# Thinner and longer spread of the unsplit fp32 groups in the layer-1 phase, with a re-timed epilogue schedule on three engines

A Trainium2 kernel in raw Bass, reviewed for correctness before it was run.

## The reference

~~~python
import numpy as np
import jax
import jax.numpy as jnp
def _softmax(x, axis=-1):
    return jax.nn.softmax(x, axis=axis)
def _gelu(x):
    return jax.nn.gelu(x, approximate=True)
def _silu(x):
    return jax.nn.silu(x)
def _sigmoid(x):
    return jax.nn.sigmoid(x)
def _layernorm(x, axis=-1, eps=1e-05):
    m = jnp.mean(x, axis=axis, keepdims=True)
    v = jnp.var(x, axis=axis, keepdims=True)
    return (x - m) / jnp.sqrt(v + eps)
def _scatter_add(tgt, idx, src, axis=0):
    return tgt.at[idx].add(src)
def _segment_sum(src, seg, n):
    return jax.ops.segment_sum(src, seg, n)
kernel_name = 'mk_adj_resnorm_d2_adj_r2_3b35c4'
def setup_inputs(seed: int=0):
    np.random.seed(seed)
    _w = jnp.asarray
    def _rec_inputs():
        import jax
        import jax.numpy as jnp
        _gk = jax.random.key(seed)
        x = -6.503e-05 + 0.07158 * jax.random.normal(jax.random.fold_in(_gk, 1), (8192, 128), jnp.float32)
        _a = jax.random.bernoulli(jax.random.fold_in(_gk, 2), 0.000244141, (8192, 8192))
        _a = jnp.logical_or(_a, jnp.eye(8192, dtype=bool))
        _af = _a.astype(jnp.float32)
        _af = _af / jnp.maximum(_af.sum(-1, keepdims=True), 1.0)
        adj = _af
        return (x, adj)
    x, adj = _rec_inputs()
    def _L0_gnn_setup():
        import jax, jax.numpy as jnp
        import numpy as np
        EPS = 1e-05
        MIN_NORM = 1e-15
        def _norm(x):
            return jnp.maximum(jnp.linalg.norm(x, axis=-1, keepdims=True), MIN_NORM)
        def _artanh(x):
            return jnp.arctanh(jnp.clip(x, -1.0 + EPS, 1.0 - EPS))
        def expmap0(u):
            un = _norm(u)
            return jnp.tanh(un) * u / un
        def logmap0(y):
            yn = _norm(y)
            return _artanh(yn) * y / yn
        def mobius_matvec(W, x):
            mx = x @ W
            xn = _norm(x)
            mxn = _norm(mx)
            res = jnp.tanh(mxn / xn * _artanh(xn)) * mx / mxn
            zero = jnp.all(mx == 0.0, axis=-1, keepdims=True)
            return jnp.where(zero, 0.0, res)
        def mobius_scalar_mul(r, x):
            xn = _norm(x)
            return jnp.tanh(r * _artanh(xn)) * x / xn
        def _clamp_abs(x, eps=1e-10):
            return jnp.where(x >= 0.0, jnp.maximum(x, eps), jnp.minimum(x, -eps))
        key = jax.random.key(seed)
        k1, k2, k3 = jax.random.split(key, 3)
        N, D_IN, D_OUT = (4096, 128, 128)
        AVG_DEG = 64.0
        v = 0.1 * jax.random.normal(k1, (N, D_IN), dtype=jnp.float32)
        X = expmap0(v)
        mask = (jax.random.uniform(k2, (N, N)) < AVG_DEG / N).astype(jnp.float32)
        mask = mask + jnp.eye(N, dtype=jnp.float32)
        A_hat = mask / mask.sum(-1, keepdims=True)
        W = jax.random.uniform(k3, (D_IN, D_OUT), dtype=jnp.float32)
        return {'X': X, 'A_hat': A_hat, 'W': W}
    _L0_gnn_all = _L0_gnn_setup()
    _L0_gnn_in = {k: v for k, v in _L0_gnn_all.items() if k in ('W',)}
    del _L0_gnn_all
    def _L1_gnn_setup():
        import jax, jax.numpy as jnp
        import numpy as np
        IN_DIM = 128
        OUT_DIM = 128
        N = 8192
        key = jax.random.key(seed)
        k_x, k_adj, k_w, k_b = jax.random.split(key, 4)
        x = jax.random.normal(k_x, (N, IN_DIM), dtype=jnp.float32)
        adj = jax.random.uniform(k_adj, (N, N), dtype=jnp.float32)
        bound = 1.0 / np.sqrt(2 * IN_DIM)
        W = jax.random.uniform(k_w, (OUT_DIM, 2 * IN_DIM), dtype=jnp.float32, minval=-bound, maxval=bound)
        b = jax.random.uniform(k_b, (OUT_DIM,), dtype=jnp.float32, minval=-bound, maxval=bound)
        return {'x': x, 'adj': adj, 'W': W, 'b': b}
    _L1_gnn_all = _L1_gnn_setup()
    _L1_gnn_in = {k: v for k, v in _L1_gnn_all.items() if k in ('W', 'b')}
    del _L1_gnn_all
    return {'x': x, 'adj': adj, 'L0_gnn_W': _L0_gnn_in['W'], 'L1_gnn_W': _L1_gnn_in['W'], 'L1_gnn_b': _L1_gnn_in['b']}
def reference(x, adj, L0_gnn_W, L1_gnn_W, L1_gnn_b):
    import jax
    import jax.numpy as jnp
    def _L0_gnn_ref(X, A_hat, W):
        import jax, jax.numpy as jnp
        import numpy as np
        EPS = 1e-05
        MIN_NORM = 1e-15
        def _norm(x):
            return jnp.maximum(jnp.linalg.norm(x, axis=-1, keepdims=True), MIN_NORM)
        def _artanh(x):
            return jnp.arctanh(jnp.clip(x, -1.0 + EPS, 1.0 - EPS))
        def expmap0(u):
            un = _norm(u)
            return jnp.tanh(un) * u / un
        def logmap0(y):
            yn = _norm(y)
            return _artanh(yn) * y / yn
        def mobius_matvec(W, x):
            mx = x @ W
            xn = _norm(x)
            mxn = _norm(mx)
            res = jnp.tanh(mxn / xn * _artanh(xn)) * mx / mxn
            zero = jnp.all(mx == 0.0, axis=-1, keepdims=True)
            return jnp.where(zero, 0.0, res)
        def mobius_scalar_mul(r, x):
            xn = _norm(x)
            return jnp.tanh(r * _artanh(xn)) * x / xn
        def _clamp_abs(x, eps=1e-10):
            return jnp.where(x >= 0.0, jnp.maximum(x, eps), jnp.minimum(x, -eps))
        XW = mobius_matvec(W, X)
        sq = jnp.sum(XW * XW, axis=-1, keepdims=True)
        gamma = 2.0 / jnp.maximum(1.0 - sq, EPS)
        nominator = A_hat @ (gamma * XW)
        denominator = _clamp_abs(A_hat @ (gamma - 1.0))
        two_mean = nominator / denominator
        m = mobius_scalar_mul(0.5, two_mean)
        r = A_hat.sum(-1, keepdims=True)
        AXW = mobius_scalar_mul(r, m)
        return expmap0(jax.nn.relu(logmap0(AXW)))
    def _L1_gnn_ref(x, adj, W, b):
        import jax, jax.numpy as jnp
        import numpy as np
        IN_DIM = 128
        OUT_DIM = 128
        N = 8192
        h_N = jnp.matmul(adj, x)
        h_cat = jnp.concatenate([x, h_N], axis=-1)
        out = jnp.maximum(jnp.einsum('nd,od->no', h_cat, W) + b, 0.0)
        return out
    x = _layernorm(x + _L0_gnn_ref(x, adj, L0_gnn_W), axis=-1)
    x = _layernorm(x + _L1_gnn_ref(x, adj, L1_gnn_W, L1_gnn_b), axis=-1)
    return x
_drawn_inputs = setup_inputs
def setup_inputs(seed=0):
    import zlib
    import numpy as np
    out = dict(_drawn_inputs(seed))
    spreads = {}
    factors = {}
    for name, (base, spread) in spreads.items():
        noise = np.random.default_rng([zlib.crc32(name.encode()), seed]).standard_normal(out[name].shape)
        drawn = base * np.exp(spread * noise) if base else spread * noise
        out[name] = jnp.asarray(drawn.astype(out[name].dtype))
    for name, factor in factors.items():
        out[name] = (out[name] * factor).astype(out[name].dtype)
    return out
~~~

## The kernel before

This version passed the check below.

Parts that the change does not touch are left out, as marked.

~~~python
from contextlib import ExitStack
import numpy as np
import concourse.bass as bass
from concourse import mybir
F32 = mybir.dt.float32
F32R = mybir.dt.float32r
BF16 = mybir.dt.bfloat16
ALU = mybir.AluOpType
ACT = mybir.ActivationFunctionType
X_AXIS = mybir.AxisListType.X
P = 128
N = 8192
D = 128
BLOCK = 1024
NB = N // BLOCK
TPB = BLOCK // P
NT = N // P
GT = 2
GROUPS = TPB // GT
BANK = 512
HALVES = BLOCK // BANK
SPLIT_SLOTS = 2
PLAIN = (0, 2)
EXT = 2
QUAD = 32
QUADS = P // QUAD
EPS = 1e-5
MIN_NORM_SQ = 1e-30
DEN_EPS = 1e-10
CLIP = float(np.float32(1.0) - np.float32(EPS))
ATANH_CLIP = float(np.arctanh(np.float64(np.float32(CLIP))))
SERIES_BELOW = 0.25
SERIES = [1.0 / 15, 1.0 / 13, 1.0 / 11, 1.0 / 9, 1.0 / 7, 1.0 / 5, 1.0 / 3]
CHUNK_TILES = BANK // P
CHUNKS = NT // CHUNK_TILES
SLICES = NT // TPB
QUARTERS = 4
def build(nc, adj_t, x, x_t, w0, w1_t, bias, out):
    with ExitStack() as ctx:
        def sb(name, shape, dt=F32):
            return ctx.enter_context(nc.sbuf_tensor(name, shape, dt))
        def ps(name, shape):
            return ctx.enter_context(nc.psum_tensor(name, shape, F32))
        def sem(name):
            return ctx.enter_context(nc.semaphore(name))
        feats = sb("feats", [P, 2, NT, D])
        partial = sb("partial", [P, NB, BLOCK])
# ... lines 48 to 51 left out
        f_lo = sb("f_lo", [P, SPLIT_SLOTS, 2, GT, D], F32R)
        f_plain = sb("f_plain", [P, len(PLAIN), GT, D])
        f_ext = sb("f_ext", [P, SPLIT_SLOTS, GT, QUAD])
        extras = sb("extras", [P, NT, EXT])
# ... lines 56 to 146 left out
        def wide(stat, width=D):
            return stat.unsqueeze(2).to_broadcast([P, stat.shape[1], width])
        def fused(result, a, scalar, b, op_a, op_b):
            return nc.vector.scalar_tensor_tensor(out=result, in0=a, scalar=scalar, in1=b, op0=op_a, op1=op_b)
        def artanh(dve, steps, c, ratio_out, ratio_sem):
            num, den = ratio_out
# ... lines 153 to 180 left out
        def normalize(dve, steps, rows, mean, var, std, t1, tile):
# ... lines 182 to 186 left out
            return last
        def down(top, k):
            return k * -1 + top
        def visit_1a(i, j):
            return i * (2 * NB - 2) + j * 2
        def visit_1b(i, j):
            return i * (2 * NB - 2) + j * 2 + 2 * NB
        def visit_2a(j):
            return j * 2 + 2 * NB * NB
        def visit_2b(u, v):
            return u * (u + 1) + v * 2 + 2 * NB * (NB + 1)
        def acc_0(i):
            return (p_l0, p_misc)[i % 2]
        def acc_2(s):
            return (p_l0, p_l1)[s % 2]
        def by_rows(bank):
# ... lines 203 to 240 left out
        def _(pool):
# ... lines 242 to 274 left out
            with pool.Fori(1, NB - 1) as s:
                pool.wait_ge(x1t_ready, s + 1)
                stage_x1(down(NB - 1, s))
                store(down(NB, s), s)
            store(1, NB - 1)
            pool.wait_ge(y_stored, 16 * NB)
        @block.tensor
        def _(pe):
# ... lines 283 to 287 left out
            for c in range(CHUNKS):
# ... lines 289 to 296 left out
                mm.then_inc(mx_ready, 1)
            def products(acc, stationary, moving, start):
                for h in range(HALVES):
                    mm = pe.matmul(acc[:, h * BANK:(h + 1) * BANK], stationary,
                                   moving[:, h * BANK:(h + 1) * BANK],
                                   start=start, stop=False, skip_group_check=True)
                return mm
            def extra_products(g, first):
                for t in range(GT):
                    for h in range(HALVES):
                        rows = (t * HALVES + (h + g) % HALVES) * QUAD
                        mm = pe.matmul(p_ext[rows:rows + QUAD, h * BANK:(h + 1) * BANK], f_ext[:, g % SPLIT_SLOTS, t],
                                       raw[:, g, t, h * BANK:(h + 1) * BANK],
                                       start=first and g < HALVES, stop=False, skip_group_check=True)
                mm.then_inc(ext_taken, 1)
            def visit(n2, layer0, layer1, acc_l0=None, first0=False, first1=False, between=None, acc_l1=p_l1,
                      plain=(), row=None):
                for g in range(GROUPS):
                    if between and g in between:
                        between[g]()
                    s = g % SPLIT_SLOTS
                    group = n2 * (GROUPS // 2) + g
                    if g in plain:
                        pe.wait_ge(f_hi_ready, group + 1)
                        pe.wait_ge(raw_landed[g], n2 * 8 + 16)
                        for t in range(GT):
                            mm = products(acc_l1, f_plain[:, PLAIN.index(g), t], raw[:, g, t],
                                          first1 and g == 0 and t == 0)
                        mm.then_inc(split_slot_free, 1)
                        continue
                    pe.wait_ge(f_ready, group * 2 + 2)
                    for t in range(GT):
                        pe.wait_ge(a_lo_ready, group * GT + (t + 1))
                        start = g == 0 and t == 0
                        hi, lo = a_hi[:, s, t], a_lo[:, s, t]
                        if layer0 and t == GT - 1:
                            if g == 0 and row is not None:
                                pe.wait_ge(ext_copied, row)
                            extra_products(g, first0)
                        if layer0:
                            products(acc_l0, f_hi[:, s, 0, t], hi, first0 and start)
                            products(acc_l0, f_hi[:, s, 0, t], lo, False)
                            mm = products(acc_l0, f_lo[:, s, 0, t], hi, False)
                        if layer1:
                            products(acc_l1, f_hi[:, s, 1, t], hi, first1 and start)
                            products(acc_l1, f_hi[:, s, 1, t], lo, False)
                            mm = products(acc_l1, f_lo[:, s, 1, t], hi, False)
                    mm.then_inc(split_slot_free, 1)
            def close(acc):
                pe.matmul(acc[:, 0:1], zeros[:, 0:P], zeros[:, 0:1], start=False, stop=False,
                          skip_group_check=True).then_inc(sums_ready, 1)
            def turn_rows(i, k):
# ... lines 349 to 357 left out
            def turn(i, k):
                return {1: lambda: (turn_rows(i, k), turn_ext(i))}
            pe.wait_ge(mx_copied, CHUNKS)
            visit(0, True, False, acc_0(0), first0=True)
# ... lines 362 to 364 left out
            def rows_1(i, k):
                if k != 1 or not isinstance(i, int) or i > 1:
                    pe.wait_ge(mean_ready, i - 1)
                visit(visit_1a(i, i), True, False, acc_0(k), first0=True, between=turn(i - 1, k + 1), row=i)
                if not isinstance(i, int) or i + 1 < NB:
                    with pe.Fori(i + 1, NB) as j:
                        visit(visit_1a(i, j), True, False, acc_0(k))
                pe.wait_ge(ext_read, i)
                visit(visit_1b(i, 0), True, True, acc_0(k), first1=True)
                if not isinstance(i, int) or i > 1:
                    with pe.Fori(1, i) as j:
                        visit(visit_1b(i, j), True, True, acc_0(k))
# ... lines 377 to 381 left out
                rows_1(w * 2 + 4, 0)
            rows_1(NB - 1, 1)
            def turn_x1(s):
                pe.wait_ge(x1_staged, s + 1)
                if not isinstance(s, int) or s > 0:
                    pe.wait_ge(x1t_copied, s)
                for t in range(TPB):
                    mm = pe.transpose(p_ext[:, t * P:(t + 1) * P], x_res[:, t], ident[:])
                mm.then_inc(x1t_ready, 1)
            def linear(s):
                if isinstance(s, int) and s == 0:
                    pe.wait_ge(mean_ready, NB)
                else:
                    pe.wait_ge(linear_read, s)
                pe.wait_ge(hn_copied, s + 1)
                pe.wait_ge(x1t_copied, s + 1)
                for t in range(TPB):
                    o = by_rows(p_misc)[:, t]
                    pe.matmul(o, x1_t[:, t * P:(t + 1) * P], w1_sb[:, 0], start=True, stop=False)
                    pe.matmul(o, sums_t[:, t * P:(t + 1) * P], w1_sb[:, 1], start=False, stop=False)
                    mm = pe.matmul(o, ones_row[:], bias_sb[:], start=False, stop=True)
                mm.then_inc(linear_ready, 1)
            pe.wait_ge(mean_ready, NB - 1)
            pe.wait_ge(linear_weights_landed, 32)
            for j in range(3):
                visit(visit_2a(j), False, True, first1=j == 0, plain=PLAIN, acc_l1=acc_2(0),
                      between=turn(NB - 1, NB - 1) if j == 0 else None)
            with pe.Fori(3, NB) as j:
                visit(visit_2a(j), False, True, acc_l1=acc_2(0))
            close(acc_2(0))
            def rows_2(u, odd):
                acc = acc_2(odd + 1)
                if not isinstance(u, int) or u > 0:
                    pe.wait_ge(hn_copied, u)
                else:
                    pe.wait_ge(ext_read, NB)
                visit(visit_2b(u, 0), False, True, first1=True, acc_l1=acc, plain=PLAIN,
                      between={1: lambda: turn_x1(u), GROUPS - 1: lambda: linear(u)})
                if not isinstance(u, int) or u > 0:
                    with pe.Fori(1, u + 1) as v:
                        visit(visit_2b(u, v), False, True, acc_l1=acc)
                close(acc)
            rows_2(0, 0)
            rows_2(1, 1)
            with pe.Fori(1, (NB - 2) // 2) as w:
                rows_2(w * 2, 0)
                rows_2(w * 2 + 1, 1)
            rows_2(NB - 2, 0)
            turn_x1(NB - 1)
            linear(NB - 1)
        @block.scalar
        def _(act):
            per_slice = TPB // CHUNK_TILES
            for c in range(CHUNKS):
                act.wait_ge(mx_ready, c + 1)
                bank = banks[c % len(banks)].rearrange("p (t d) -> p t d", d=D)
                nc.scalar.activation(feats[:, 0, c * CHUNK_TILES:(c + 1) * CHUNK_TILES], bank, ACT.Copy)
                if c >= 2 * per_slice:
                    act.wait_ge(mx_sq_summed, c // per_slice - 1)
                part = c % per_slice * CHUNK_TILES
                nc.scalar.activation((big_a, big_b)[c // per_slice % 2][:, part:part + CHUNK_TILES], bank,
                                     ACT.Square).then_inc(mx_copied, 1)
            act.wait_ge(setup_norms_sq, 1)
            nc.scalar.activation(st0[:, 8:10], st0[:, 0:2], ACT.Sqrt).then_inc(setup_norms, 1)
            act.wait_ge(setup_ratio, 1)
            nc.scalar.activation(st0[:, 2], st0[:, 2], ACT.Ln).then_inc(setup_log, 1)
            act.wait_ge(setup_angle, 1)
            nc.scalar.activation(st0[:, 10], st0[:, 2], ACT.Tanh).then_inc(setup_tanh, 1)
            nc.scalar.activation(st0[:, 11], st0[:, 2], ACT.Exp, scale=-2.0).then_inc(setup_tanh, 1)
            def split(n2, j, g, layer0, layer1, x1_blocks, between, plain):
                s = g % SPLIT_SLOTS
                group = n2 * (GROUPS // 2) + g
                act.wait_ge(split_slot_free, group + 1)
                tiles = bass.ds(j * TPB + g * GT, GT)
                if layer0 and not layer1:
                    act.wait_ge(feats_ready, j + 1)
                    nc.scalar.activation(f_hi[:, s, 0], feats[:, 0, tiles], ACT.Copy).then_inc(f_hi_ready, 1)
                elif g in plain:
                    act.wait_ge(x1_ready, x1_blocks)
                    nc.scalar.activation(f_plain[:, PLAIN.index(g)], feats[:, 1, tiles], ACT.Copy)\
                        .then_inc(f_hi_ready, 1)
                elif layer1 and not layer0:
                    act.wait_ge(x1_ready, x1_blocks)
                    nc.scalar.activation(f_hi[:, s, 1], feats[:, 1, tiles], ACT.Copy).then_inc(f_hi_ready, 1)
                else:
                    act.wait_ge(x1_ready, x1_blocks)
                    nc.scalar.activation(f_hi[:, s], feats[:, :, tiles], ACT.Copy).then_inc(f_hi_ready, 1)
                if g not in plain:
                    act.wait_ge(raw_landed[g], n2 * 8 + 16)
                for t in range(GT):
                    if g not in plain:
                        nc.scalar.activation(a_hi[:, s, t], raw[:, g, t], ACT.Copy)\
                            .then_inc(a_hi_ready, 1 + GT if t == 0 and g - 1 in plain else 1)
                    if g * GT + t in between:
                        between[g * GT + t]()
            def visit(n2, j, layer0, layer1, between=None, x1_blocks=None, plain=()):
                for g in range(GROUPS):
                    split(n2, j, g, layer0, layer1, j + 1 if x1_blocks is None else x1_blocks,
                          between or {}, plain)
            def copy_l0(k):
                def copy(i):
                    act.wait_ge(sums_ready, i + 1)
                    nc.scalar.activation(ext_t[:], p_ext[:], ACT.Copy).then_inc(ext_copied, 1)
                    nc.scalar.activation(sums_t[:], acc_0(k)[:], ACT.Copy).then_inc(l0_copied, 1)
                return copy
            def table(func, result, source, source_ready, result_ready):
                return lambda i: (act.wait_ge(source_ready, i + 1),
                                  nc.scalar.activation(result, source, func).then_inc(result_ready, 1))
            square_mean = table(ACT.Square, big_b[:], big_a[:], mean_ready, mean_squared)
            root_mean = table(ACT.Sqrt, st[:, 4], st[:, 3], mean_norm_sq, mean_norm)
            log_ratio = table(ACT.Ln, st[:, 6], st[:, 6], ratio_ready, log_ready)
            root_relu = table(ACT.Sqrt, st[:, 11], st[:, 10], relu_norm_sq, relu_root)
            tanh_relu = table(ACT.Tanh, st[:, 12], st[:, 11], relu_norm, relu_tanh)
            root_var = table(ACT.Sqrt, st[:, 15], st[:, 14], var0_ready, std0_ready)
            tight = {6: square_mean, 7: root_mean, 8: log_ratio, 10: root_relu, 11: tanh_relu, 13: root_var}
            loose = {6: square_mean, 8: root_mean, 10: log_ratio, 14: root_relu, 16: tanh_relu,
                     19: root_var}
            def part(i, table, k, parity):
                return {h - k * TPB: (lambda f=f: f(i)) for h, f in {1: copy_l0(parity), **table}.items()
                        if h // TPB == k}
            with act.Fori(0, NB) as j:
                visit(visit_1a(0, j), j, True, False)
            for k in range(3):
                visit(visit_1a(1, 1 + k), 1 + k, True, False, part(0, loose, k, 0))
            with act.Fori(4, NB) as j:
                visit(visit_1a(1, j), j, True, False)
            visit(visit_1b(1, 0), 0, True, True)
            def rows_1(i, table, k):
                visit(visit_1a(i, i), i, True, False, part(i - 1, table, 0, k + 1))
                if not isinstance(i, int) or i + 1 < NB:
                    with act.Fori(i + 1, NB) as j:
                        visit(visit_1a(i, j), j, True, False)
                peeled = max(table) // TPB
                for j in range(peeled):
                    visit(visit_1b(i, j), j, True, True, part(i - 1, table, j + 1, k + 1))
                with act.Fori(peeled, i) as j:
                    visit(visit_1b(i, j), j, True, True)
            rows_1(2, tight, 0)
            with act.Fori(0, (NB - 4) // 2) as w:
                rows_1(w * 2 + 3, loose, 1)
                rows_1(w * 2 + 4, loose, 0)
            rows_1(NB - 1, loose, 1)
            def copy_x1t(s):
                act.wait_ge(x1t_ready, s + 1)
                nc.scalar.activation(x1_t[:], p_ext[:], ACT.Copy).then_inc(x1t_copied, 1)
            root_1 = table(ACT.Sqrt, st[:, 18], st[:, 17], var1_ready, std1_ready)
            relu_1 = table(ACT.Relu, big_a[:], by_rows(p_misc), linear_ready, linear_read)
            for k in range(3):
                visit(visit_2a(k), k, False, True, part(NB - 1, loose, k, NB - 1), plain=PLAIN)
            with act.Fori(3, NB) as j:
                visit(visit_2a(j), j, False, True)
            visit(visit_2b(0, 0), NB - 1, False, True, {5: lambda: copy_x1t(0)}, plain=PLAIN)
            with act.Fori(1, NB - 1) as u:
                visit(visit_2b(u, 0), NB - 1, False, True,
                      {0: lambda: relu_1(u - 1), 3: lambda: root_1(u - 1), 5: lambda: copy_x1t(u)},
                      x1_blocks=NB, plain=PLAIN)
                with act.Fori(1, u + 1) as v:
                    visit(visit_2b(u, v), down(NB - 1, v), False, True, x1_blocks=NB)
            relu_1(NB - 2)
            copy_x1t(NB - 1)
            root_1(NB - 2)
            act.wait_ge(y_ready, NB - 1)
            relu_1(NB - 1)
            root_1(NB - 1)
        @block.vector
        def _(dve):
            nc.vector.memset(f_ext[:], 0.0)
            dve.wait_ge(ident_ready, 1)
            nc.vector.tensor_reduce(add_quads[:], ident[:].rearrange("p (q c) -> p c q", q=QUADS)[:, 0:EXT],
                                    X_AXIS, ALU.add).then_inc(add_quads_ready, 1)
            setup = Steps()
            x_norm_sq, mx_norm_sq, ratio, clipped, t1, t2, scale, g1 = (st0[:, c] for c in range(8))
            x_norm, mx_norm, tanh, q = (st0[:, c] for c in range(8, 12))
            for c in range(SLICES):
                tiles = slice(c * TPB, (c + 1) * TPB)
                dve.wait_ge(x_squared, c + 1)
                nc.vector.tensor_reduce(x_norm_sq[:, tiles], (y_out, x_res)[c % 2][:], X_AXIS, ALU.add)\
                    .then_inc(x_sq_summed, 1)
                dve.wait_ge(mx_copied, (c + 1) * TPB // CHUNK_TILES)
                nc.vector.tensor_reduce(mx_norm_sq[:, tiles], (big_a, big_b)[c % 2][:], X_AXIS, ALU.add)\
                    .then_inc(mx_sq_summed, 1)
            dve.wait_ge(x_sq_summed, SLICES)
            dve.wait_ge(mx_sq_summed, SLICES)
            nc.vector.tensor_scalar(st0[:, 0:2], st0[:, 0:2], MIN_NORM_SQ, None, ALU.max).then_inc(setup_norms_sq, 1)
            dve.wait_ge(setup_norms, 1)
            refine_root(dve, setup, st0[:, 0:2], st0[:, 8:10], st0[:, 2:4])
            setup.done(dve, nc.vector.tensor_scalar(clipped, x_norm, CLIP, None, ALU.min))
            artanh(dve, setup, clipped, (ratio, t1), setup_ratio)
            setup.done(dve, nc.vector.reciprocal(g1, x_norm))
# ... lines 571 to 577 left out
            setup.done(dve, nc.vector.tensor_tensor(scale, scale, tanh, ALU.mult))
            setup.done(dve, nc.vector.tensor_scalar(t1, q, 1.0, None, ALU.add))
            setup.done(dve, nc.vector.reciprocal(t1, t1))
            setup.done(dve, fused(q, q, 4.0, t1, ALU.mult, ALU.mult))
            setup.done(dve, nc.vector.tensor_tensor(q, q, t1, ALU.mult))
            gamma = t2
            setup.done(dve, nc.vector.tensor_scalar(q, q, EPS, None, ALU.max))
            setup.done(dve, nc.vector.reciprocal(gamma, q))
            setup.done(dve, fused(scale, gamma, 2.0, scale, ALU.mult, ALU.mult))
# ... lines 587 to 591 left out
            scale_feats(0)
            def split(n2, j, g, layer0, layer1, between, plain):
                s = g % SPLIT_SLOTS
                group = n2 * (GROUPS // 2) + g
                tiles = bass.ds(j * TPB + g * GT, GT)
                if g in plain:
                    for t in range(GT):
                        if g * GT + t in between:
                            between[g * GT + t]()
                    return
                after_plain = g - 1 in plain
                dve.wait_ge(f_hi_ready, group + 1)
                which = slice(0 if layer0 else 1, 2 if layer1 else 1)
                for w in range(which.start, which.stop):
                    low = nc.vector.tensor_tensor(f_lo[:, s, w], feats[:, w, tiles],
                                                  f_hi[:, s, w].bitcast(F32), ALU.subtract)
                    if w == which.start:
                        low.then_inc(f_ready, 1 if layer0 else 4 if after_plain else 2)
                if layer0:
                    nc.vector.tensor_copy(f_ext[:, s, :, 0:EXT], extras[:, tiles]).then_inc(f_ready, 1)
                for t in range(GT):
                    dve.wait_ge(a_hi_ready, group * GT + (t + 1))
                    nc.vector.tensor_tensor(a_lo[:, s, t], raw[:, g, t], a_hi[:, s, t].bitcast(F32),
                                            ALU.subtract)\
                        .then_inc(a_lo_ready, 1 + GT if t == 0 and after_plain else 1)
                    if g * GT + t in between:
                        between[g * GT + t]()
            def visit(n2, j, layer0, layer1, between=None, plain=()):
                for g in range(GROUPS):
                    split(n2, j, g, layer0, layer1, between or {}, plain)
            def copy_partial(i, steps):
                dve.wait_ge(sums_ready, i + 1)
                if isinstance(i, int) and i == 0:
                    nc.vector.memset(partial[:, i], 0.0).then_inc(partial_copied, 1)
                else:
                    nc.vector.tensor_copy(partial[:, i], p_l1[:]).then_inc(partial_copied, 1)
            (den, weight, sign, mean_sq, norm, clipped_0, log, s1, s2, _, relu_sq, relu_root_, tanh_0, mean, var,
             std, mean_1, var_1, std_1, s3) = (st[:, c] for c in range(20))
            def read_ext(i, steps):
                dve.wait_ge(rows_ready, i + 1)
                nc.vector.tensor_copy(ext_rows[:], p_l1[:, 0:TPB * EXT].rearrange("p (t e) -> p t e", e=EXT))\
                    .then_inc(ext_read, 1)
            def two_mean(i, steps, k):
                dve.wait_ge(ext_read, i + 1)
                total = ext_rows[:, :, 0]
                steps.done(dve, nc.vector.tensor_scalar(sign, total, 0.0, None, ALU.is_ge))
                steps.done(dve, nc.vector.tensor_scalar(sign, sign, 2.0, -1.0, ALU.mult, ALU.add))
                steps.done(dve, nc.vector.tensor_tensor(den, total, sign, ALU.mult))
                steps.done(dve, fused(den, den, DEN_EPS, sign, ALU.max, ALU.mult))
                steps.done(dve, nc.vector.reciprocal(den, den))
                nc.vector.tensor_tensor(big_a[:], by_rows(acc_0(k)), wide(den), ALU.mult).then_inc(mean_ready, 1)
            def mean_length(i, steps):
                dve.wait_ge(mean_squared, i + 1)
                steps.done(dve, nc.vector.tensor_reduce(mean_sq, big_b[:], X_AXIS, ALU.add))
                nc.vector.tensor_scalar(mean_sq, mean_sq, MIN_NORM_SQ, None, ALU.max).then_inc(mean_norm_sq, 1)
            def artanh_begin(i, steps):
                dve.wait_ge(mean_norm, i + 1)
                refine_root(dve, steps, mean_sq, norm, s1)
                steps.done(dve, nc.vector.tensor_scalar(clipped_0, norm, CLIP, None, ALU.min))
                artanh(dve, steps, clipped_0, (log, s1), ratio_ready)
            def artanh_weight(i, steps):
                dve.wait_ge(log_ready, i + 1)
                artanh_end(dve, steps, clipped_0, log, s1, s2, log)
# ... lines 655 to 658 left out
                steps.done(dve, nc.vector.tensor_tensor(weight, weight, s1, ALU.mult))
            def relu_length(i, steps):
                steps.done(dve, nc.vector.tensor_tensor(big_a[:], big_a[:], wide(weight), ALU.mult))
                steps.done(dve, nc.vector.scalar_tensor_tensor(out=big_b[:], in0=big_a[:], scalar=0.0, in1=big_a[:],
                                                               op0=ALU.max, op1=ALU.mult))
                steps.done(dve, nc.vector.tensor_reduce(relu_sq, big_b[:], X_AXIS, ALU.add))
                nc.vector.tensor_scalar(relu_sq, relu_sq, MIN_NORM_SQ, None, ALU.max).then_inc(relu_norm_sq, 1)
            def relu_root_end(i, steps):
                dve.wait_ge(relu_root, i + 1)
                steps.done(dve, nc.vector.reciprocal(s1, relu_root_))
                steps.done(dve, fused(s1, s1, 0.5, relu_sq, ALU.mult, ALU.mult))
                fused(relu_root_, relu_root_, 0.5, s1, ALU.mult, ALU.add).then_inc(relu_norm, 1)
            def residual_0(i, steps):
                dve.wait_ge(relu_tanh, i + 1)
                steps.done(dve, nc.vector.reciprocal(s1, relu_root_))
                steps.done(dve, nc.vector.tensor_tensor(tanh_0, tanh_0, s1, ALU.mult))
                steps.done(dve, nc.vector.scalar_tensor_tensor(out=big_a[:], in0=big_a[:], scalar=0.0,
                                                               in1=wide(tanh_0), op0=ALU.max, op1=ALU.mult))
                dve.wait_ge(x_res_landed, 16 * i + 16)
                steps.done(dve, nc.vector.tensor_tensor(big_a[:], big_a[:], x_res[:], ALU.add))
            def moments_0(i, steps):
                moments(dve, steps, big_a[:], mean, var, var0_ready)
            def x1_end(i, steps):
                dve.wait_ge(std0_ready, i + 1)
                normalize(dve, steps, big_a, mean, var, std, s1,
                          lambda t: feats[:, 1, i * TPB + t] if isinstance(i, int) else
                          feats[:, 1, bass.ds(i * TPB + t, 1)].rearrange("p a d -> p (a d)")).then_inc(x1_ready, 1)
            tight = {1: copy_partial, 4: read_ext, 5: two_mean, 6: mean_length, 7: artanh_begin, 8: artanh_weight,
                     9: relu_length, 10: relu_root_end, 11: residual_0, 12: moments_0, 13: x1_end}
            loose = {1: copy_partial, 4: read_ext, 5: two_mean, 7: mean_length, 9: artanh_begin, 11: artanh_weight,
                     13: relu_length, 15: relu_root_end, 17: residual_0, 18: moments_0, 20: x1_end}
            POST_STEPS = 45
            END_STEPS = 9
            def part(i, steps, table, k, parity):
                return {h - k * TPB: (lambda f=f: f(i, steps, parity) if f is two_mean else f(i, steps))
                        for h, f in table.items() if h // TPB == k}
            visit(0, 0, True, False, {t: (lambda j=t + 1: scale_feats(j)) for t in range(NB - 1)})
            with dve.Fori(1, NB) as j:
                visit(visit_1a(0, j), j, True, False)
            def end_1(i):
                return Steps(POST_STEPS * i + setup.n)
            def check(steps, n):
                assert steps.n == n, (steps.n, n)
            steps = end_1(0)
            for k in range(3):
                visit(visit_1a(1, 1 + k), 1 + k, True, False, part(0, steps, loose, k, 0))
            check(steps, POST_STEPS)
            with dve.Fori(4, NB) as j:
                visit(visit_1a(1, j), j, True, False)
            visit(visit_1b(1, 0), 0, True, True)
            def rows_1(i, table, k):
                steps = end_1(i - 1)
                visit(visit_1a(i, i), i, True, False, part(i - 1, steps, table, 0, k + 1))
                if not isinstance(i, int) or i + 1 < NB:
                    with dve.Fori(i + 1, NB) as j:
                        visit(visit_1a(i, j), j, True, False)
                peeled = max(table) // TPB
                for j in range(peeled):
                    visit(visit_1b(i, j), j, True, True, part(i - 1, steps, table, j + 1, k + 1))
                check(steps, POST_STEPS)
                with dve.Fori(peeled, i) as j:
                    visit(visit_1b(i, j), j, True, True)
            rows_1(2, tight, 0)
            with dve.Fori(0, (NB - 4) // 2) as w:
                rows_1(w * 2 + 3, loose, 1)
                rows_1(w * 2 + 4, loose, 0)
            rows_1(NB - 1, loose, 1)
            def add_sums(i, s, acc):
                dve.wait_ge(sums_ready, NB + s + 1)
                nc.vector.tensor_tensor(sums_t[:], acc[:], partial[:, i], ALU.add).then_inc(hn_copied, 1)
            def residual_1(i, s, steps):
                dve.wait_ge(linear_read, s + 1)
                steps.done(dve, nc.vector.tensor_tensor(big_a[:], big_a[:], feats[:, 1, bass.ds(i * TPB, TPB)],
                                                        ALU.add))
            def moments_1(steps):
                moments(dve, steps, big_a[:], mean_1, var_1, var1_ready)
            def y_end(s, steps):
                dve.wait_ge(std1_ready, s + 1)
                dve.wait_ge(y_free, s + 1)
                normalize(dve, steps, big_a, mean_1, var_1, std_1, s3, lambda t: y_out[:, t]).then_inc(y_ready, 1)
            def end_2(s):
                return Steps(END_STEPS * s + (setup.n + POST_STEPS * NB))
            steps = end_1(NB - 1)
            for k in range(3):
                visit(visit_2a(k), k, False, True, part(NB - 1, steps, loose, k, NB - 1), PLAIN)
            check(steps, POST_STEPS)
            with dve.Fori(3, NB) as j:
                visit(visit_2a(j), j, False, True)
            visit(visit_2b(0, 0), NB - 1, False, True, {5: lambda: add_sums(0, 0, acc_2(0))}, PLAIN)
            def end_of(i, s, steps):
                return {1: lambda: residual_1(i, s, steps), 2: lambda: moments_1(steps), 4: lambda: y_end(s, steps)}
            def rows_2(u, odd):
                steps = end_2(u - 1)
                before = NB if isinstance(u, int) and u == 1 else None
                visit(visit_2b(u, 0), NB - 1, False, True,
                      {**end_of(0 if before else down(NB + 1, u), u - 1, steps),
                       5: lambda: add_sums(down(NB, u), u, acc_2(odd))}, PLAIN)
                check(steps, END_STEPS)
                with dve.Fori(1, u + 1) as v:
                    visit(visit_2b(u, v), down(NB - 1, v), False, True)
            rows_2(1, 1)
            with dve.Fori(1, (NB - 2) // 2) as w:
                rows_2(w * 2, 0)
                rows_2(w * 2 + 1, 1)
            rows_2(NB - 2, 0)
            add_sums(1, NB - 1, acc_2(NB - 1))
            for i, s in ((2, NB - 2), (1, NB - 1)):
                steps = end_2(s)
                for f in end_of(i, s, steps).values():
                    f()
                check(steps, END_STEPS)
def kernel(x, adj, L0_gnn_W, L1_gnn_W, L1_gnn_b):
    import concourse.bacc as bacc
    from concourse.bass_utils import run_bass_kernel_spmd
    x, adj, w0, w1, b = (np.asarray(a) for a in (x, adj, L0_gnn_W, L1_gnn_W, L1_gnn_b))
    adj_t = adj.reshape(NB, BLOCK, NB, GROUPS, GT, P).transpose(0, 2, 3, 5, 4, 1)
    arrays = {
        "adj_t": np.ascontiguousarray(adj_t),
        "x": np.ascontiguousarray(x),
        "x_t": np.ascontiguousarray(x.T),
        "w0": np.ascontiguousarray(w0),
        "w1_t": np.ascontiguousarray(w1.T),
        "bias": np.ascontiguousarray(b.reshape(1, D)),
    }
    nc = bacc.Bacc("TRN2", target_bir_lowering=False, num_devices=1)
    ins = [nc.dram_tensor(n, a.shape, F32, kind="ExternalInput").ap() for n, a in arrays.items()]
    out = nc.dram_tensor("out", (N, D), F32, kind="ExternalOutput").ap()
    build(nc, *ins, out)
    r = run_bass_kernel_spmd(nc, [arrays], core_ids=[0])
    return r.results[0]["out"]
~~~

## The change

In visits that serve layer 1 only, some tile groups skip the hi/lo F32R split and go to the PE as plain fp32, which leaves ScalarE and VectorE room for the row epilogues. The change keeps one plain group per such visit instead of two. It spreads the last layer-0 epilogue over five visits with a new `slow` table. In the second half the plain group moves from the first visit of a row to the second, and the final normalisation `y_end` moves with it, so that epilogue work sits where the vector and scalar engines have slack.

~~~diff
--- before.py
+++ after.py
@@ -19,9 +19,10 @@
 GROUPS = TPB // GT
 BANK = 512
 HALVES = BLOCK // BANK
 SPLIT_SLOTS = 2
-PLAIN = (0, 2)
+PLAIN = (2,)
+SLOW_VISITS = 5
 EXT = 2
 QUAD = 32
 QUADS = P // QUAD
 EPS = 1e-5
@@ -402,24 +403,26 @@
                     mm = pe.matmul(o, ones_row[:], bias_sb[:], start=False, stop=True)
                 mm.then_inc(linear_ready, 1)
             pe.wait_ge(mean_ready, NB - 1)
             pe.wait_ge(linear_weights_landed, 32)
-            for j in range(3):
+            for j in range(SLOW_VISITS):
                 visit(visit_2a(j), False, True, first1=j == 0, plain=PLAIN, acc_l1=acc_2(0),
                       between=turn(NB - 1, NB - 1) if j == 0 else None)
-            with pe.Fori(3, NB) as j:
+            with pe.Fori(SLOW_VISITS, NB) as j:
                 visit(visit_2a(j), False, True, acc_l1=acc_2(0))
             close(acc_2(0))
             def rows_2(u, odd):
                 acc = acc_2(odd + 1)
                 if not isinstance(u, int) or u > 0:
                     pe.wait_ge(hn_copied, u)
                 else:
                     pe.wait_ge(ext_read, NB)
-                visit(visit_2b(u, 0), False, True, first1=True, acc_l1=acc, plain=PLAIN,
+                visit(visit_2b(u, 0), False, True, first1=True, acc_l1=acc,
                       between={1: lambda: turn_x1(u), GROUPS - 1: lambda: linear(u)})
                 if not isinstance(u, int) or u > 0:
-                    with pe.Fori(1, u + 1) as v:
+                    visit(visit_2b(u, 1), False, True, acc_l1=acc, plain=PLAIN)
+                if not isinstance(u, int) or u > 1:
+                    with pe.Fori(2, u + 1) as v:
                         visit(visit_2b(u, v), False, True, acc_l1=acc)
                 close(acc)
             rows_2(0, 0)
             rows_2(1, 1)
@@ -495,8 +498,9 @@
             root_var = table(ACT.Sqrt, st[:, 15], st[:, 14], var0_ready, std0_ready)
             tight = {6: square_mean, 7: root_mean, 8: log_ratio, 10: root_relu, 11: tanh_relu, 13: root_var}
             loose = {6: square_mean, 8: root_mean, 10: log_ratio, 14: root_relu, 16: tanh_relu,
                      19: root_var}
+            slow = {6: square_mean, 10: root_mean, 14: log_ratio, 21: root_relu, 25: tanh_relu, 33: root_var}
             def part(i, table, k, parity):
                 return {h - k * TPB: (lambda f=f: f(i)) for h, f in {1: copy_l0(parity), **table}.items()
                         if h // TPB == k}
             with act.Fori(0, NB) as j:
@@ -525,19 +529,23 @@
                 act.wait_ge(x1t_ready, s + 1)
                 nc.scalar.activation(x1_t[:], p_ext[:], ACT.Copy).then_inc(x1t_copied, 1)
             root_1 = table(ACT.Sqrt, st[:, 18], st[:, 17], var1_ready, std1_ready)
             relu_1 = table(ACT.Relu, big_a[:], by_rows(p_misc), linear_ready, linear_read)
-            for k in range(3):
-                visit(visit_2a(k), k, False, True, part(NB - 1, loose, k, NB - 1), plain=PLAIN)
-            with act.Fori(3, NB) as j:
+            for k in range(SLOW_VISITS):
+                visit(visit_2a(k), k, False, True, part(NB - 1, slow, k, NB - 1), plain=PLAIN)
+            with act.Fori(SLOW_VISITS, NB) as j:
                 visit(visit_2a(j), j, False, True)
-            visit(visit_2b(0, 0), NB - 1, False, True, {5: lambda: copy_x1t(0)}, plain=PLAIN)
-            with act.Fori(1, NB - 1) as u:
+            visit(visit_2b(0, 0), NB - 1, False, True, {5: lambda: copy_x1t(0)})
+            def rows_2(u):
                 visit(visit_2b(u, 0), NB - 1, False, True,
-                      {0: lambda: relu_1(u - 1), 3: lambda: root_1(u - 1), 5: lambda: copy_x1t(u)},
-                      x1_blocks=NB, plain=PLAIN)
-                with act.Fori(1, u + 1) as v:
-                    visit(visit_2b(u, v), down(NB - 1, v), False, True, x1_blocks=NB)
+                      {0: lambda: relu_1(u - 1), 5: lambda: copy_x1t(u), 6: lambda: root_1(u - 1)}, x1_blocks=NB)
+                visit(visit_2b(u, 1), NB - 2, False, True, x1_blocks=NB, plain=PLAIN)
+                if not isinstance(u, int):
+                    with act.Fori(2, u + 1) as v:
+                        visit(visit_2b(u, v), down(NB - 1, v), False, True, x1_blocks=NB)
+            rows_2(1)
+            with act.Fori(2, NB - 1) as u:
+                rows_2(u)
             relu_1(NB - 2)
             copy_x1t(NB - 1)
             root_1(NB - 2)
             act.wait_ge(y_ready, NB - 1)
@@ -686,8 +694,10 @@
             tight = {1: copy_partial, 4: read_ext, 5: two_mean, 6: mean_length, 7: artanh_begin, 8: artanh_weight,
                      9: relu_length, 10: relu_root_end, 11: residual_0, 12: moments_0, 13: x1_end}
             loose = {1: copy_partial, 4: read_ext, 5: two_mean, 7: mean_length, 9: artanh_begin, 11: artanh_weight,
                      13: relu_length, 15: relu_root_end, 17: residual_0, 18: moments_0, 20: x1_end}
+            slow = {1: copy_partial, 4: read_ext, 5: two_mean, 8: mean_length, 12: artanh_begin, 16: artanh_weight,
+                    20: relu_length, 23: relu_root_end, 27: residual_0, 30: moments_0, 36: x1_end}
             POST_STEPS = 45
             END_STEPS = 9
             def part(i, steps, table, k, parity):
                 return {h - k * TPB: (lambda f=f: f(i, steps, parity) if f is two_mean else f(i, steps))
@@ -738,35 +748,36 @@
                 normalize(dve, steps, big_a, mean_1, var_1, std_1, s3, lambda t: y_out[:, t]).then_inc(y_ready, 1)
             def end_2(s):
                 return Steps(END_STEPS * s + (setup.n + POST_STEPS * NB))
             steps = end_1(NB - 1)
-            for k in range(3):
-                visit(visit_2a(k), k, False, True, part(NB - 1, steps, loose, k, NB - 1), PLAIN)
+            for k in range(SLOW_VISITS):
+                visit(visit_2a(k), k, False, True, part(NB - 1, steps, slow, k, NB - 1), PLAIN)
             check(steps, POST_STEPS)
-            with dve.Fori(3, NB) as j:
+            with dve.Fori(SLOW_VISITS, NB) as j:
                 visit(visit_2a(j), j, False, True)
-            visit(visit_2b(0, 0), NB - 1, False, True, {5: lambda: add_sums(0, 0, acc_2(0))}, PLAIN)
-            def end_of(i, s, steps):
-                return {1: lambda: residual_1(i, s, steps), 2: lambda: moments_1(steps), 4: lambda: y_end(s, steps)}
+            visit(visit_2b(0, 0), NB - 1, False, True, {5: lambda: add_sums(0, 0, acc_2(0))})
             def rows_2(u, odd):
                 steps = end_2(u - 1)
-                before = NB if isinstance(u, int) and u == 1 else None
+                i = 0 if isinstance(u, int) and u == 1 else down(NB + 1, u)
                 visit(visit_2b(u, 0), NB - 1, False, True,
-                      {**end_of(0 if before else down(NB + 1, u), u - 1, steps),
-                       5: lambda: add_sums(down(NB, u), u, acc_2(odd))}, PLAIN)
+                      {1: lambda: residual_1(i, u - 1, steps), 3: lambda: moments_1(steps),
+                       5: lambda: add_sums(down(NB, u), u, acc_2(odd))})
+                visit(visit_2b(u, 1), NB - 2, False, True, {4: lambda: y_end(u - 1, steps)}, PLAIN)
                 check(steps, END_STEPS)
-                with dve.Fori(1, u + 1) as v:
-                    visit(visit_2b(u, v), down(NB - 1, v), False, True)
+                if not isinstance(u, int) or u > 1:
+                    with dve.Fori(2, u + 1) as v:
+                        visit(visit_2b(u, v), down(NB - 1, v), False, True)
             rows_2(1, 1)
             with dve.Fori(1, (NB - 2) // 2) as w:
                 rows_2(w * 2, 0)
                 rows_2(w * 2 + 1, 1)
             rows_2(NB - 2, 0)
             add_sums(1, NB - 1, acc_2(NB - 1))
             for i, s in ((2, NB - 2), (1, NB - 1)):
                 steps = end_2(s)
-                for f in end_of(i, s, steps).values():
-                    f()
+                residual_1(i, s, steps)
+                moments_1(steps)
+                y_end(s, steps)
                 check(steps, END_STEPS)
 def kernel(x, adj, L0_gnn_W, L1_gnn_W, L1_gnn_b):
     import concourse.bacc as bacc
     from concourse.bass_utils import run_bass_kernel_spmd
~~~

## The check

The check is the build for the chip, then a run in the instruction-level simulator with its race detector on. The run must end, and the outputs must be finite and agree with the reference within bounds. The ways it can end:

A. it passes
B. a data race: two accesses to the same memory (SBUF, PSUM or DRAM) that nothing orders, a PSUM bank conflict among them
C. a semaphore race: a wait that different increments can meet, or an increment or clear that is not ordered with a wait and can change what the wait sees
D. deadlock or hang: instructions wait on each other for ever, whether the build finds the cycle, the simulator stops, or the run times out
E. NaN or inf turns up in an output or on the way
F. wrong values: finite, but they differ from the reference by more than the check allows
G. a read of memory that was never written or still holds another tile's data, or an access out of bounds
H. the build refuses the kernel: no space, an operand or instruction that the hardware rules do not allow, or a check of the builder such as low-precision accumulation
I. the chip stops the program with an error

## The review, before the run

**Visit sequences.** All three engines run 2a as five peeled visits plus `Fori(SLOW_VISITS, NB)`. In 2b they all run (0,0), then (1,0), (1,1), then (u,0), (u,1), (u,2..u) for u = 2..6. `Fori(2, u + 1)` never runs with zero trips. The column blocks NB-1, NB-2 and `down(NB-1, v)` agree on ScalarE and VectorE.

**Counts with `PLAIN = (2,)`.**
- `f_ready` gains 2+2+0+4 = 8 per visit, and PE waits `group * 2 + 2`. Safe.
- `a_hi_ready` and `a_lo_ready` stand at 8v+4 after group 1. The first tile of group 3 adds 3, giving 8v+7, which equals (4v+3)*2+1. Safe.
- `f_hi_ready` and `split_slot_free` gain one per group, plain or not. Safe.

**`f_plain`, now one slot.** The write for group 4v+2 waits `split_slot_free >= 4v+3`. With two slots free at the start, group 4v is then done, and so is the previous plain group. Safe.

**`slow` table.** ScalarE's entries stand at 6, 10, 14, 21, 25, 33 and VectorE's at 1, 4, 5, 8, 12, 16, 20, 23, 27, 30, 36. Each wait looks back to an earlier position, so there is no cycle. `x1_end` at 36 falls in visit 4, inside the five peeled visits and before 2a(7) needs `x1_ready >= 8`. The step check still covers 45.

**2b deadlock.** `linear(u)` before group 3 needs `add_sums` and `copy_x1t` at position 5. Both need only PE group 0 and `turn_x1(u)`. Pool stages the next x1 before its store, so a later `y_end` does not block it. Safe.

**Other buffers.**
- `sums_t` is ordered by `sums_ready`.
- `x1_t` is ordered by `x1t_ready`.
- `p_misc` is ordered by `linear_read`.
- `std_1` is ordered by `var1_ready`.
- Accumulator starts still fall on group 0 of (u,0).
- The raw loader is not shown. Its waits should hold if they are uniform or keyed on `PLAIN`.

**`big_a` between rows, the least trusted place.** ScalarE's `relu_1(u)` overwrites `big_a` and waits only for `linear_ready`. VectorE's `y_end(u-1)` reads `big_a` in `normalize`.

Before, `y_end` stood at position 4 and `add_sums` at position 5 of the same visit. The chain `hn_copied` → `linear(u)` → `linear_ready` therefore put the read before the overwrite. Now `add_sums(u)` is in (u,0) and `y_end(u-1)` in (u,1), so that chain no longer covers the read. The only remaining order is the slot traffic.

- For u >= 2 a fully split visit (u,2) follows. ScalarE's entry to (u+1,0) needs PE to finish group 2 of (u,u). That group needs a VectorE `a_lo` issued after `y_end`. Ordered.
- For u = 1 the row ends at (1,1), the plain visit itself. Call its index w. `y_end(0)` runs in VectorE's group 4w+2.
  - ScalarE enters (2,0) on `split_slot_free >= 4w+5`, so PE has finished groups up to 4w+2.
  - That group is plain. PE waits there only for `f_hi_ready` and `raw_landed[2]`, nothing from VectorE.
  - The last VectorE signal behind it is `a_lo` of group 4w+1, issued before `y_end(0)`.
  - `relu_1(1)` runs at position 0, after one `a_hi`. Its `linear_ready >= 2` came from `linear(1)` in (1,0).
  - `raw_landed[0]` needs only old raw readers.

So no wait orders the `big_a` reads of `y_end(0)` before the write of `relu_1(1)`. Group 4w+3 would have ordered them, but ScalarE waits for it only at g = 1 of (2,0). The tail uses `act.wait_ge(y_ready, NB - 1)` for this same hazard; the row loop has no such wait. The Trainium skill's architecture overview says engines run in parallel and synchronise only through semaphores. In time the read probably finishes first, so values may be right, but a race detector should report the pair.

**Numerics.** Fewer fp32 groups and more three-product groups stay within what passed before.

Chances: A 18, B 68, C 3, D 4, E 1, F 3, G 1, H 2, I 0.
Forecast: B.

## The result

The version failed with a data race.

~~~text
RaceCondition: Single-core race (core 0)
WRITE(big_a) without proper synchronization with prior op READ(big_a) which is DVE instruction #1898, but this WRITE is only synchronized with DVE instructions through #1893.
Prior Instruction I-10041 : DVE TensorScalarPtr wait:S[dve_step]>=400 out=[dt.float32@y_out_set:[[1024, 128], [1, 128]]] in=[dt.float32@big_a_set:[[1024, 128], [1, 128]], dt.float32@st_set+128:[[160, 128], [1, 1]], dt.float32@st_set+152:[[160, 128], [1, 1]]] op0=AluOpType.subtract reverse0=False op1=AluOpType.mult reverse1=False apply_transpose=False is_tensor_scalar_addr=False is_scalar_tensor_tensor=False is_tensor_tensor_scan=False negate_second_output=False 
Current Instruction I-6362 : ACT Activation wait:S[linear_ready]>=R[Activation_Activation___fori_6337_i_snap_6340] out=[dt.float32@big_a_set:[[1024, 128], [1, 1024]]] in=[dt.float32@p_misc_set:[[1024, 128], [1, 1024]], 0, 1, 0] func=ActivationFunctionType.Relu  update:S[linear_read]++1
~~~

## The repair

A later version passed the same check. Against the failing version:

~~~diff
--- before.py
+++ after.py
@@ -530,20 +530,24 @@
                 nc.scalar.activation(x1_t[:], p_ext[:], ACT.Copy).then_inc(x1t_copied, 1)
             root_1 = table(ACT.Sqrt, st[:, 18], st[:, 17], var1_ready, std1_ready)
             relu_1 = table(ACT.Relu, big_a[:], by_rows(p_misc), linear_ready, linear_read)
             for k in range(SLOW_VISITS):
                 visit(visit_2a(k), k, False, True, part(NB - 1, slow, k, NB - 1), plain=PLAIN)
             with act.Fori(SLOW_VISITS, NB) as j:
                 visit(visit_2a(j), j, False, True)
             visit(visit_2b(0, 0), NB - 1, False, True, {5: lambda: copy_x1t(0)})
             def rows_2(u):
+                def relu_last():
+                    if not isinstance(u, int):
+                        act.wait_ge(y_ready, u - 1)
+                    relu_1(u - 1)
                 visit(visit_2b(u, 0), NB - 1, False, True,
-                      {0: lambda: relu_1(u - 1), 5: lambda: copy_x1t(u), 6: lambda: root_1(u - 1)}, x1_blocks=NB)
+                      {0: relu_last, 5: lambda: copy_x1t(u), 6: lambda: root_1(u - 1)}, x1_blocks=NB)
                 visit(visit_2b(u, 1), NB - 2, False, True, x1_blocks=NB, plain=PLAIN)
                 if not isinstance(u, int):
                     with act.Fori(2, u + 1) as v:
                         visit(visit_2b(u, v), down(NB - 1, v), False, True, x1_blocks=NB)
             rows_2(1)
             with act.Fori(2, NB - 1) as u:
                 rows_2(u)
             relu_1(NB - 2)
             copy_x1t(NB - 1)
~~~

## Why

The fault is a write-after-read race on `big_a`. VectorE's `y_end` reads it; ScalarE's `relu_1` overwrites it with the next block's linear output.

**Naming the two instructions.** The write is the `ACT.Relu` from `p_misc` into `big_a`, with a wait on `linear_ready` held in a loop register. That is `relu_1(u - 1)` inside `act.Fori(2, NB - 1)`. The read goes to `y_out` and takes scalars at `st_set+128` and `st_set+152`. `st` has 160 elements per partition, 20 columns of 8, so these are column 16 (`mean_1`) and column 19 (`s3`), tile 0. That is the first tile of `normalize` in `y_end`.

**The order that held before.** `y_end(u-1)` stood at position 4 of visit (u,0) and `add_sums` at position 5. VectorE therefore issued the reads before the `hn_copied` increment. That increment led through `pe.wait_ge(hn_copied, s + 1)` in `linear(u)` to `linear_ready`, and so to `relu_1(u)` in (u+1,0).

**What the change did.** `add_sums` stays in (u,0), while `y_end` moves to position 4 of (u,1), after it. The wait on `linear_ready` no longer covers the reads. Only slot traffic is left.

For u = 1 the row ends with (1,1). Call its visit index w; its groups are 4w to 4w+3.
- VectorE runs `y_end(0)` in group 4w+2. That group is plain, so VectorE signals nothing for it.
- ScalarE enters (2,0) at group 4w+4 and waits `split_slot_free` at 4w+5. With two initial credits, PE has then finished group 4w+2. The credits lie in left-out lines and are inferred.
- For the plain group 4w+2, PE waits only on `f_hi_ready` and `raw_landed[g]`. Its newest evidence of VectorE is the second `a_lo` of group 4w+1.
- `relu_1(1)` follows at position 0 and writes `big_a`.

The message fits: order holds through #1893 and the read is #1898. If #1893 is that `a_lo`, four instructions lie between it and the first tile. That agrees with a `normalize` of four preparatory steps, though its body is left out.

For u >= 2 a split visit (u,2) follows the plain one. Its `a_lo` comes after `y_end`, and PE must consume it before ScalarE leaves the row. So the count leaves only the first trip, u = 2. The message does not print u, but the read waits on `dve_step` for a fixed 400, not for a register as the loop's Relu does. So it is in an unrolled VectorE row, and of those only `rows_2(1, 1)`, which runs `y_end(0)`, comes just before a write inside ScalarE's loop.

**The repair.** `relu_last` puts `act.wait_ge(y_ready, u - 1)` before `relu_1(u - 1)`. The block last read from `big_a` is s = u-2. Its `y_end` ends with `.then_inc(y_ready, 1)` on the last tile, which brings the count to u-1. At u = 2 that is `y_ready >= 1`, exactly `y_end(0)`. VectorE's queue is in order, so the last tile covers the earlier ones. This is a real dependency from reader to writer, so it cures the fault.

The `isinstance` guard only drops a wait for 0 at u = 1. The dictionary entry `0: relu_last` attaches the wait, and positions 5 and 6 keep their entries. No other line of the repair matters. The tail's `relu_1(NB - 2)` gained no wait and needs none: (6,2) to (6,6) follow `y_end(5)`.

`SLOW_VISITS`, the `slow` table and the single `f_plain` slot play no part. Keeping group 2 of (1,1) split would by the same count also restore an order by accident; not run. Whether the values came out wrong in the failing run is not shown.

## On a chip

It could do harm: the Trainium skill's architecture overview says the engines run in parallel, meet only at semaphores, and that unsynchronised access to the same memory is a real hazard. If ScalarE's Relu landed early, `y_end` would normalise the next block's values and write wrong rows. Whether chip timing ever brings that about is not shown.

## The review in hindsight

The review named the race, the two instructions and the trip. The deciding step was to ask what ordered `y_end(u-1)` before `relu_1(u)` in the old version, and to find that `hn_copied` did so only because `add_sums` came after `y_end` on VectorE. It then tested the slot traffic row by row and found that (1,1) alone has no split visit behind it in its row. The tool's gap of a few VectorE instructions agrees with its claim that the last VectorE signal is the `a_lo` of group 4w+1.

One remark had nothing behind it: "In time the read probably finishes first" rests on no timing, and nothing printed supports it. The two initial slot credits, and the statement on `raw_landed[0]`, were also taken from lines that are left out, though both fit the result.

## What to carry to other kernels

When an epilogue step moves to a later place in one engine's program, list every buffer it reads and find the semaphore that tells the next writer the read is over. An increment that used to follow the step may now precede it and no longer cover it. Check the shortest trip of a triangular loop by itself: in longer trips later visits can order things by accident, and a group for which an engine sends no signal adds by itself no order from that engine beyond its earlier signals. Where the reader already counts its completions, as `y_ready` does here, make the writer wait on that count.
